# A change to a kernel

A Trainium2 kernel in raw Bass. Each change is traced through the code before it is run; then its result is given, and at the end why.

## The inputs

From the reference program:

~~~python
kernel_name = 'mk_xattn_seq_d2_seqx_r4_294ca2'
~~~

The reference program's inputs, by name, type and shape:

~~~text
x: float32 [16, 112, 320]
ctx_768: float32 [16, 375, 192]
L0_xattn_Wq: float32 [320, 320]
L0_xattn_Wk: float32 [192, 320]
L0_xattn_Wv: float32 [192, 320]
L0_xattn_Wq_ca: float32 [4, 320]
L0_xattn_Wk_ca: float32 [192, 320]
L0_xattn_Wv_ca: float32 [192, 320]
L0_xattn_Wout: float32 [320, 320]
L0_xattn_b_out: float32 [320]
L1_xattn_Wq: float32 [320, 320]
L1_xattn_Wk: float32 [192, 320]
L1_xattn_Wv: float32 [192, 320]
L1_xattn_Wo: float32 [320, 320]
L1_xattn_bo: float32 [320]
~~~

## The kernel

This version passes the check below. Parts that the changes do not touch are left out, as marked.

~~~python
from contextlib import ExitStack
import concourse.bass as bass
from concourse import mybir
F32 = mybir.dt.float32
F32R = mybir.dt.float32r
ALU = mybir.AluOpType
ACT = mybir.ActivationFunctionType
AX = mybir.AxisListType.X
B, SQ, HID = 16, 112, 320
SK, CAD, NTOK = 375, 192, 4
SKE = SK - NTOK
SKP = SK + 1
H0, D0 = 8, 40
H1, D1 = 20, 16
KC, NKC = 125, 3
P = 128
SCALE0 = float(D0) ** -0.5
SCALE1 = float(D1) ** -0.5
KV_COLS = 1344
W_K0, W_K1, W_V0, W_V1 = 0, 320, 704, 1024
C_KV = 0
C_WQ0 = 2 * KV_COLS
C_WQ1 = C_WQ0 + 3 * HID
C_WO1 = C_WQ1 + 3 * HID
C_WO0 = C_WO1 + 3 * HID
C_ALL = C_WO0 + 3 * HID
# ... lines 27 to 32 left out
MT_BUFS = 4
UNITS = [
    ([("V1_0", -1)], [("q1T_0", -1)], [("V1_1", -1)], [("W2", 1), ("PV2", 0)]),
    ([("q1T_1", -1), ("V1_2", -1)], [("q1T_2", -1)], [("q0", 1)], [("N1a", -2), ("K1_0", 0)]),
    ([("K1_1", 0)], [("S3", 0)], [("N1b", -2), ("S2_0", 1)], [("S2_1", 1)]),
    ([("K1_2", 0)], [("K0_0", 1)], [("hn1T", -2)], [("K0_1", 1)]),
    ([("K0_2", 1)], [("N0", 0), ("p3T", 0)], [("out1", -2)], [("q0T_0", 1)]),
    ([("hn0T", 0)], [("V0_0", 1), ("q0T_1", 1)], [("out0", 0)], [("T2_0", 1)]),
# ... lines 41 to 48 stand in the diff
            if 0 <= t + off < B and not (off == 1 and t < 0)]
ORDER = [(name, 0) for name in FIRST_UNITS] + [
    u for t in ITERATIONS for i in range(SLOTS) for phase in PHASES for u in units_of(t, i, phase)]
AT = {u: n for n, u in enumerate(ORDER)}
# ... lines 53 to 67 left out
def scored_at(t, i, before=0):
# ... lines 69 to 73 left out
def xattn_kernel(nc, xT, xpad, ctxT, caS, caT, w_all, w_ca, wqT, bd96, consts, bias, out):
    g_rows = nc.dram_tensor("g_rows", [B, 3, 32, HID], F32, kind="Internal").ap()
    with ExitStack() as ctx:
        def sb(name, shape, dt=F32):
            return ctx.enter_context(nc.sbuf_tensor(name, shape, dt))
        def sem(name):
            return ctx.enter_context(nc.semaphore(name))
        WH = sb("WH", [P, C_ALL], F32R)
        WL = sb("WL", [P, C_ALL], F32R)
        arena = sb("arena", [P, 4928])
        stage = sb("stage", [P, 4, NKC, SKP])
        PT = arena[:, 0:2688].rearrange("p (s k n) -> p s k n", s=2, k=NKC)
# ... lines 86 to 89 left out
        k0_stack = sb("k0_stack", [P, H0, SKP], F32R)
        k1_stack = [sb(f"k1_stack{i}", [P, H1 // 2, SKP], F32R) for i in range(2)]
        v0 = sb("v0", [P, NKC, H0 * 64])
        v1 = [sb(f"v1_{i}", [P, NKC, H1 * 32]) for i in range(2)]
        ctx_raw = sb("ctx_raw", [P, 2, SKP])
        ctx_hi = [sb(f"ctx_hi{i}", [P, 2, SKP], F32R) for i in range(2)]
        ctx_lo = [sb(f"ctx_lo{i}", [P, SKP], F32R) for i in range(2)]
        x_raw = sb("x_raw", [P, 3, SQ])
# ... lines 98 to 101 left out
        q1T = sb("q1T", [P, H1 // 2, 2, SQ], F32R)
        odd_rows = sb("odd_rows", [P, 1])
# ... lines 104 to 115 left out
        caT_sb = sb("caT_sb", [P, 2, B * NTOK])
        gst = sb("gst", [96, HID], F32R)
        ca_raw = sb("ca_raw", [96, SQ])
        ca_st = sb("ca_st", [96, SQ], F32R)
# ... lines 120 to 126 left out
        mask3 = cst[:, 136:160].rearrange("p (c h) -> p c h", c=3)
# ... lines 128 to 134 left out
        p3 = sb("p3", [SQ, H0, NTOK])
        p3w = sb("p3w", [SQ, 3, H0 * NTOK])
        p3T = sb("p3T", [96, SQ], F32R)
        negmax3 = sb("negmax3", [SQ, H0])
# ... lines 139 to 150 stand in the diff
                return kv[:, :, W_K0:W_K0 + HID] if i == 1 else kv[:, :, W_K1:KV_COLS]
            return whole[:, {0: slice(C_WQ0, C_WQ1), 2: slice(C_WQ1, C_WO0), 4: slice(C_WO0, C_ALL)}[i]].unsqueeze(1)
# ... lines 153 to 163 stand in the diff
        bankX = [ctx.enter_context(nc.psum_tensor(f"bankX{i}", [P, 512], F32)) for i in range(2)]
        bank_mT = bankO[0:GROUP, 0:SQ]
        gq_banks = [bankST[:, 2, :], bankO[:, :], bankS[:, 0, :], bankS[:, 1, :]]
        g_banks = [bankST[:, 0, :], bankST[:, 1, :], bankST[:, 2, :], bankO[:, :]]
        w_loaded = [sem(f"w_loaded{i}") for i in range(5)]
        w_ca_loaded = sem("w_ca_loaded")
        w_qT_loaded = sem("w_qT_loaded")
        bd_loaded = sem("bd_loaded")
        bias_loaded = sem("bias_loaded")
        const_loaded = sem("const_loaded")
        w_rounded = sem("w_rounded")
        w_split = sem("w_split")
        zeroed = sem("zeroed")
        q1T_zeroed = sem("q1T_zeroed")
        q1T_cleared = sem("q1T_cleared")
        q1T_rounded = sem("q1T_rounded")
        v_cleared = sem("v_cleared")
        token_done = sem("token_done")
        token_drained = sem("token_drained")
        gq_done = sem("gq_done")
        gq_drained = sem("gq_drained")
        g_done = sem("g_done")
        g_rounded = sem("g_rounded")
        g_split = sem("g_split")
        g_stored = sem("g_stored")
# ... lines 189 to 216 left out
        x_split = sem("x_split")
        ctx_split = sem("ctx_split")
# ... lines 219 to 227 left out
        p3_split = sem("p3_split")
        rec_done = sem("rec_done")
# ... lines 230 to 236 stand in the diff
            nch = 3 if r < 4 else 2
            moves = []
            for part, src in enumerate((k1_lo, k1_hi, k1_hi)):
                to = 64 * (r % 2) + D1 * part
                moves.append((k1_stack[b % 2][to:to + D1, r // 2:r // 2 + 4 * (nch - 1) + 1:4, :].bitcast(F32),
# ... lines 242 to 245 left out
        def _(sp):
# ... lines 247 to 250 left out
            def load_weights(i):
                sp.dma_start(raw_weights[i], weight_part(i, w_all)).then_inc(w_loaded[i], 16)
            def load_x(b):
                if b > 0:
                    sp.wait_ge(x_split, b)
                    sp.wait_ge(ca_split, b)
                    sp.wait_ge(unit_filled, filled("W2", b - 1))
                sp.dma_start(x_raw[:, :, :].rearrange("p c q -> p (c q)").unsqueeze(1), xT_cols[:, b:b + 1, :])\
                    .then_inc(x_loaded, 16)
                sp.dma_start(ca_raw[:, :].unsqueeze(1), caS_cols[:, b:b + 1, :]).then_inc(ca_loaded, 16)
            def load_ctx(b):
                if b > 0:
                    sp.wait_ge(ctx_split, b)
                sp.dma_start(ctx_raw[:, :, :].rearrange("p c n -> p (c n)").unsqueeze(1), ctx_cols[:, b:b + 1, :])\
                    .then_inc(ctx_loaded, 16)
            def load_xp(b):
                if b > 0:
                    sp.wait_ge(xb_ready, b)
                    sp.wait_ge(unit_filled, filled("PV2", b - 1))
# ... lines 270 to 276 stand in the diff
                for r in rs:
                    nch = 3 if r < 2 else 2
                    for part, src in enumerate((k0_lo, k0_hi, k0_hi)):
                        to = D0 * part
# ... lines 281 to 322 stand in the diff
                    load_x(t + 2)
                    load_ctx(t + 2)
# ... lines 325 to 330 left out
                if 0 <= t - 2:
                    sp.wait_ge(bank_drained[bank("out1", t - 2)], drained("out1", t - 2))
                    sp.dma_start(out[t - 2], x1b[t % 2][:, :]).then_inc(out_stored[t % 2], 16)
            for i in range(2):
                sp.wait_ge(out_stored[i], 16 * (B // 2))
        @block.gpsimd
        def _(pool):
            def rounded(hi, src):
                rows, cols = src.shape
                return nc.gpsimd.tensor_tensor(hi, src, one[0:rows, :].broadcast_to((rows, cols)), ALU.mult)
            def split_ca(b):
# ... lines 342 to 349 stand in the diff
                pool.wait_ge(x_loaded, 16 * (b + 1))
                pool.wait_ge(ca_split, b + 1)
# ... lines 352 to 383 stand in the diff
            def normalise2(b):
                pool.wait_ge(rsum2_done, b + 1)
                pool.wait_ge(w2_expanded if b == 0 else ctx_split, b + 1)
                nc.gpsimd.tensor_tensor(prob2[0:SQ], prob2[0:SQ],
                                        rsum2[:, :].unsqueeze(2).broadcast_to((SQ, H0, SQ)),
                                        ALU.mult).then_inc(prob2_ready, 1)
# ... lines 390 to 405 left out
            def stack_k1(b, rs):
                if b >= 2:
                    pool.wait_ge(st_done, NUMBER[1, b - 2, G1 - 1] + 1)
                pool.wait_ge(bank_drained[bank("K1_2", b)], drained("K1_2", b))
                for r in rs:
# ... lines 411 to 445 stand in the diff
                        nc.gpsimd.memset(v1[i][:, :, :].rearrange("p k (h d) -> p k h d", d=32)[:, :, :, D1:D1 + 1],
                                         1.0).then_inc(zeroed, 1)
# ... lines 448 to 459 left out
        def _(act):
            def round_weights(i):
                act.wait_ge(w_loaded[i], 16)
# ... lines 463 to 471 stand in the diff
                n = NUMBER[g]
                dst = PT[:, n % 2]
# ... lines 474 to 479 stand in the diff
                        .then_inc(exp_done, 1)
                else:
                    nc.scalar.activation(dst[0:KC], bankST[0:KC, :, 0:GROUP * SQ], ACT.Exp).then_inc(exp_done, 1)
            def place_m(g):
                layer, b, k = g
                n = NUMBER[g]
                src = mT[:, n % MT_BUFS, :].bitcast(F32)
                act.wait_ge(mT_copied, n + 1)
                if layer == 0:
                    act.dma_start(q0T[M_ROW0:M_ROW0 + 1, GROUP * k:GROUP * k + GROUP, :].bitcast(F32),
                                  src.unsqueeze(1)).then_inc(m0_placed, 16)
                else:
                    act.dma_start(q1T[M_ROW1:M_ROW1 + 1, 2 * k:2 * k + 2, :, :].bitcast(F32),
                                  src.unsqueeze(1)).then_inc(m1_placed, 16)
            def exps2(b, half):
                act.wait_ge(max2_done, 2 * b + half + 1)
                X = bankX[bank(f"S2_{half}", b)]
                for h in range(4 * half, 4 * half + 4):
                    last = nc.scalar.activation(prob2[0:SQ, h, :], X[0:SQ, (h % 4) * SQ:(h % 4 + 1) * SQ], ACT.Exp,
                                                bias=negmax2[:, h:h + 1], accum_out=sum2[:, h:h + 1])
                last.then_inc(bank_drained[bank(f"S2_{half}", b)], 1)
            def unit(name, b):
                X = bankX[bank(name, b)]
# ... lines 503 to 515 left out
                if kind == "K1":
# ... lines 517 to 519 left out
                    rows = P if i < 2 else 64
                    nc.scalar.activation(k1_hi[0:rows, i, :].bitcast(F32R), X[0:rows, 0:SKP], ACT.Copy)\
                        .then_inc(k1_rounded, 1)
                elif kind == "K0":
                    if i == 0 and b >= 1:
                        act.wait_ge(k0_stacked, 16 * DMAS_K0 * b)
                    rows = 120 if i < 2 else 80
                    nc.scalar.activation(k0_hi[0:rows, i, :].bitcast(F32R), X[0:rows, 0:SKP], ACT.Copy)\
# ... lines 528 to 534 stand in the diff
                                         X[0:KC, 0:HID].rearrange("p (h d) -> p h d", h=H0), ACT.Copy)\
                        .then_inc(free, 1)
                elif kind == "V1":
                    if i == 0 and b < 2:
                        act.wait_ge(zeroed, 6 + b)
# ... lines 540 to 544 left out
                elif kind == "q0":
                    if b == 0:
                        act.wait_ge(zeroed, 1)
                    dst = qn[:, 0:H0 * 120].rearrange("p (h a d) -> p h a d", h=H0, a=3)[:, :, 0:3:2, :]
                    src = X[0:SQ, 0:HID].rearrange("p (h d) -> p h d", h=H0).unsqueeze(2)
                    nc.scalar.activation(dst, src.broadcast_to((SQ, H0, 2, D0)), ACT.Copy, scale=SCALE0)\
                        .then_inc(q0_rounded, 1)
                elif kind == "q1":
                    dst = qn[:, :].rearrange("p (h a d) -> p h a d", h=H1, a=4)[:, :, 0:3:2, :]
                    src = X[0:SQ, 0:HID].rearrange("p (h d) -> p h d", h=H1).unsqueeze(2)
                    nc.scalar.activation(dst, src.broadcast_to((SQ, H1, 2, D1)), ACT.Copy, scale=SCALE1)\
                        .then_inc(q1_rounded, 1)
                elif kind == "q0T":
                    if b >= 1:
                        act.wait_ge(st_done, NUMBER[0, b - 1, i] + 1)
                    nc.scalar.activation(q0T[0:M_ROW0, 4 * i:4 * i + 4, :].rearrange("p h q -> p (h q)"),
                                         X[0:M_ROW0, 0:4 * SQ], ACT.Copy).then_inc(free, 1)
                elif kind == "q1T":
                    g = 4 if i < 2 else 2
                    if b == 0:
                        act.wait_ge(q1T_cleared, 1)
# ... lines 566 to 570 left out
                elif kind == "W2":
                    if b >= 1:
                        act.wait_ge(w2_expanded, b)
                    nc.scalar.activation(w2s[:, :], X[0:96, 0:SQ], ACT.Copy, scale=SCALE0).then_inc(w2_rounded, 1)
                elif kind == "T2":
                    nc.scalar.activation(prob2T[0:SQ, 4 * i:4 * i + 4, :].rearrange("p h q -> p (h q)"),
                                         X[0:SQ, 0:4 * SQ], ACT.Copy).then_inc(free, 1)
# ... lines 578 to 584 left out
                elif kind == "p3T":
                    nc.scalar.activation(p3T[:, :], X[0:96, 0:SQ], ACT.Copy).then_inc(free, 1)
            def round_p3(b):
                act.wait_ge(p3_ready, b + 1)
# ... lines 589 to 613 stand in the diff
                    for u in units_of(t, i, 0):
                        unit(*u)
# ... lines 616 to 623 left out
                    for phase in (2, 3):
                        for u in units_of(t, i, phase):
                            unit(*u)
# ... lines 627 to 653 stand in the diff
                nc.vector.tensor_scalar(gq[:, m, :].rearrange("p (b h k) -> p h b k", b=B, h=H0),
                                        gq_banks[m].rearrange("p (h b k) -> p h b k", h=H0, b=B), SCALE0, None,
# ... lines 656 to 664 stand in the diff
                                                      op1=ALU.subtract)
            def maximum(g, pair):
                layer, b, k = g
                n = NUMBER[g]
                keys = SKE if layer == 0 else SK
# ... lines 670 to 676 left out
            def copy_o(g):
# ... lines 678 to 680 left out
                if layer == 0:
                    dst, src = o0T[:, 2 * k:2 * k + 2, :].rearrange("p c q -> p (c q)"), bankO[:, 0:2 * SQ]
                else:
                    at = (2 + n % 2) * SQ
                    dst, src = o1T[:, k, :], bankO[:, at:at + SQ]
                nc.vector.tensor_copy(dst, src).then_inc(o_copied, 1)
            def normalised(name, b, dst, X, heads, width, d, rec, ready):
                dve.wait_ge(unit_filled, filled(name, b))
                src = X[0:SQ, 0:heads * width].rearrange("p (h w) -> p h w", h=heads)
                nc.vector.reciprocal(rec.unsqueeze(2), src[:, :, d:d + 1]).then_inc(rec_done, 1)
# ... lines 691 to 694 left out
            def unit(name, b):
                X = bankX[bank(name, b)]
# ... lines 697 to 699 left out
                if kind == "K1":
                    dve.wait_ge(k1_rounded, 3 * b + i + 1)
                    rows = P if i < 2 else 64
                    nc.vector.tensor_tensor(k1_lo[0:rows, i, :].bitcast(F32R), X[0:rows, 0:SKP],
                                            k1_hi[0:rows, i, :], ALU.subtract).then_inc(free, 1)
# ... lines 705 to 754 left out
                elif kind in ("hn0T", "hn1T", "x1T"):
# ... lines 756 to 759 left out
                    nc.vector.tensor_tensor(act_hi[64:128, 2, :], X[0:64, 2 * SQ:3 * SQ],
                                            act_hi[0:64, 2, :].bitcast(F32), ALU.subtract).then_inc(free, 1)
# ... lines 762 to 766 left out
            def reciprocal2(b):
                dve.wait_ge(bank_drained[bank("S2_0", b)], drained("S2_0", b))
                dve.wait_ge(bank_drained[bank("S2_1", b)], drained("S2_1", b))
                nc.vector.reciprocal(rsum2[:, :], sum2[:, :]).then_inc(rsum2_done, 1)
            def normalise3(b):
# ... lines 772 to 776 left out
                nc.vector.tensor_tensor(p3[:, :, :], p3[:, :, :],
                                        rsum3[:, :].unsqueeze(2).broadcast_to((SQ, H0, NTOK)), ALU.mult)\
                    .then_inc(p3_ready, 1)
            def split_p3(b):
                dve.wait_ge(p3_rounded, b + 1)
# ... lines 782 to 804 stand in the diff
                    if g:
                        maximum(g, 0)
                    for u in units_of(t, i, 0):
                        unit(*u)
# ... lines 809 to 827 left out
        def _(pe):
            pe.wait_ge(const_loaded, 16)
            def token_products():
                pe.wait_ge(w_ca_loaded, 32)
                for n in range(2):
                    for c in range(3):
                        m = P if c < 2 else 64
                        for a in range(2):
                            k = P if a == 0 else 64
                            last = nc.tensor.matmul(bankST[0:m, n, c * 64:c * 64 + 64],
                                                    wca[0:k, a, n * HID + c * P:n * HID + c * P + m],
                                                    caT_sb[0:k, a, :], start=(a == 0), stop=(a == 1))
                    last.then_inc(token_done, 1)
            spans = [(0, 0, 4, True, False), (1, 3, 4, False, True), (1, 4, 7, True, False), (2, 6, 7, False, True),
                     (2, 7, 8, True, True)]
            def query_keys(m):
                if m == 0:
                    pe.wait_ge(w_qT_loaded, 16)
                    pe.wait_ge(token_drained, 1)
                for c, h0, h1, start, stop in spans:
                    k = P if c < 2 else 64
                    cols = slice(h0 * B * NTOK, h1 * B * NTOK)
                    last = nc.tensor.matmul(gq_banks[m][:, cols], wqT_sb[0:k, c, m * P:m * P + P], k2bd[0:k, c, cols],
                                            start=start, stop=stop)
                last.then_inc(gq_done, 1)
            def out_values(m):
                if m == 0:
                    pe.wait_ge(w_loaded[4], 16)
# ... lines 856 to 865 stand in the diff
                    last = nc.tensor.matmul(dst, lhs, rhs, start=(n == 0), stop=(n == len(passes) - 1))
                return last
            def unit(name, b):
                X = bankX[bank(name, b)]
# ... lines 870 to 873 left out
                if kind in ("K0", "K1"):
                    hi, lo = ctx_hi[b % 2], ctx_lo[b % 2]
# ... lines 876 to 884 stand in the diff
                        (WH[:, a], hi[:, 0, :]), (WH[:, a], lo[:, :]), (WL[:, a], hi[:, 0, :]),
                        (WH[:, c], hi[:, 1, :]), (WL[:, c], hi[:, 1, :])])
                elif kind in ("V0", "V1"):
                    hi, lo = ctx_hi[b % 2], ctx_lo[b % 2]
                    at = W_V0 if kind == "V0" else W_V1
# ... lines 890 to 896 stand in the diff
                elif kind in ("q0", "q1", "out0", "out1"):
# ... lines 898 to 916 stand in the diff
                        hi, lo, w = act_hi, act_lo, C_WO1
                    w0, w1, w2 = (slice(w + HID * c, w + HID * c + HID) for c in range(3))
# ... lines 919 to 924 left out
                    last = in_parts(X[0:SQ, 0:HID], passes)
                elif kind == "q0T":
                    if i == 0:
                        pe.wait_ge(bank_drained[bank("q0", b)], drained("q0", b))
                    for h in range(4):
                        c = 120 * (4 * i + h)
                        last = nc.tensor.transpose(X[0:120, h * SQ:h * SQ + SQ],
                                                   qn[:, c:c + 120].bitcast(F32), ident[0:SQ, 0:SQ])
                elif kind == "q1T":
                    if i == 0:
                        pe.wait_ge(bank_drained[bank("q1", b)], drained("q1", b))
                    for g in range(4 if i < 2 else 2):
                        c = 128 * (4 * i + g)
                        last = nc.tensor.transpose(X[:, g * SQ:g * SQ + SQ],
                                                   qn[:, c:c + 128].bitcast(F32), ident[0:SQ, 0:SQ])
                elif kind in ("hn0T", "hn1T", "x1T"):
                    src, of = {"hn0T": (hn0, "N0"), "hn1T": (hn1, "N1b"), "x1T": (x1, "out0")}[kind]
# ... lines 942 to 1030 left out
            def shifted_scores(g):
# ... lines 1032 to 1053 left out
                last.then_inc(st_done, 1)
            def attend(g, transposed):
# ... lines 1056 to 1064 left out
                src = PT[:, n % 2]
# ... lines 1066 to 1069 left out
                for c, j in at_once:
                    h = GROUP * k + j
                    if layer == 0:
                        keys = KC if c < 2 else KC - NTOK
                        dst = bankO[64 * (j % 2):64 * (j % 2) + 64, (j // 2) * SQ:(j // 2 + 1) * SQ]
                        v = v0[0:keys, c, 64 * h:64 * h + 64]
                    else:
                        keys = KC
                        at = (2 + n % 2) * SQ
                        dst = bankO[32 * j:32 * j + 32, at:at + SQ]
                        v = v1[b % 2][0:keys, c, 32 * h:32 * h + 32]
# ... lines 1081 to 1099 stand in the diff
                    g, before, late = scored_at(t, i), scored_at(t, i, 1), scored_at(t, i, LAG)
                    if g:
                        scores(g, 0)
                    for u in units_of(t, i, 0):
                        unit(*u)
# ... lines 1105 to 1140 left out
    caT = np.zeros((128, 2, B * NTOK), f)
# ... lines 1142 to 1145 left out
        for at, m in ((W_K0, L0_xattn_Wk), (W_K1, L1_xattn_Wk), (W_V0, L0_xattn_Wv), (W_V1, L1_xattn_Wv)):
# ... lines 1147 to 1153 left out
    w_ca = np.zeros((128, 2, 2 * HID), f)
# ... lines 1155 to 1157 left out
    wqT = np.zeros((384, H0, 64), f)
    wqT[0:HID, :, 0:D0] = np.asarray(L0_xattn_Wq).T.reshape(HID, H0, D0)
    wqT = np.ascontiguousarray(wqT.reshape(3, 128, H0 * 64).transpose(1, 0, 2))
# ... lines 1161 to 1183 left out
~~~

## The check

Each version is built for the chip and then run in the instruction-level simulator with its race detector on. The run must end, and the outputs must be finite and agree with the reference within bounds. A version can fail by a data race, a semaphore race, a deadlock, NaN or inf, wrong values, a read of memory that it has not written, or a refusal by the build. The simulator fills memory that was never written with NaN and refuses most reads of bytes that still belong to an earlier tile.

## Change 1, to the kernel above

~~~diff
--- before.py
+++ after.py
@@ -41,8 +41,8 @@
     ([("x1T", 0)], [("V0_1", 1), ("T2_1", 1)], [("q1", 0)], [("V0_2", 1)]),
 ]
 PHASES = range(4)
-FIRST_UNITS = ["W2", "q0", "K0_0", "K0_1", "K0_2", "S2_0", "S2_1", "q0T_0", "q0T_1", "T2_0", "T2_1",
-               "V0_0", "V0_1", "V0_2"]
+FIRST_UNITS = ["K0_0", "K0_1", "K0_2", "W2", "q0", "S2_0", "S2_1", "q0T_0", "q0T_1", "V0_0", "V0_1", "V0_2", "T2_0",
+               "T2_1"]
 ITERATIONS = range(0, B + 2)
 def units_of(t, i, phase):
     return [(name, t + off) for name, off in UNITS[i][phase]
@@ -139,12 +139,12 @@
         sum3 = sb("sum3", [SQ, H0])
         rsum3 = sb("rsum3", [SQ, H0])
         wca = gq[:, 0:3, :].rearrange("p m n -> p (m n)")[:, 0:1280].rearrange("p (a n) -> p a n", a=2)
-        wqT_sb = arena[:, 0:1536].rearrange("p (c n) -> p c n", c=3)
+        wqT_sb = v0[:, :, :]
         stage_flat = stage[:, :, :, :].rearrange("p a c n -> p (a c n)")
         k2bd = v1[0][:, :, 0:512]
-        v2bd = v0[:, :, :]
-        g_hi, g_lo = (v1[i][:, 0:2, :].rearrange("p k n -> p (k n)").rearrange("p (m n) -> p m n", m=4)
-                      for i in range(2))
+        v2bd = v1[1][:, :, 0:512]
+        g_hi, g_lo = (k1_stack[0][:, :, :].rearrange("p h n -> p (h n)")[:, 4 * HID * i:4 * HID * i + 4 * HID]
+                      .rearrange("p (m n) -> p m n", m=4) for i in range(2))
         def weight_part(i, whole):
             if i in (1, 3):
                 kv = whole[:, C_KV:C_WQ0].rearrange("p (c n) -> p c n", c=2)
@@ -153,11 +153,13 @@
         raw_weights = [
             arena[:, 0:3 * HID].unsqueeze(1),
             arena[:, 3 * HID:5 * HID].rearrange("p (c n) -> p c n", c=2),
-            v1[1][:, :, :].rearrange("p k n -> p (k n)").unsqueeze(1),
+            arena[:, 0:6 * HID].unsqueeze(1),
             stage_flat[:, 0:2 * (KV_COLS - W_K1)].rearrange("p (c n) -> p c n", c=2),
-            arena[:, 5 * HID:8 * HID].unsqueeze(1),
+            stage_flat[:, 4 * HID:7 * HID].unsqueeze(1),
         ]
-        wo0_raw = arena[:, 5 * HID:8 * HID].rearrange("p (c n) -> p c n", c=3)
+        split_order = [1, 0, 3, 4, 2]
+        parts_split = {i: n + 1 for n, i in enumerate(split_order)}
+        wo0_raw = stage_flat[:, 4 * HID:7 * HID].rearrange("p (c n) -> p c n", c=3)
         bankS = ctx.enter_context(nc.psum_tensor("bankS", [P, 2, 512], F32))
         bankST = ctx.enter_context(nc.psum_tensor("bankST", [P, NKC, 512], F32))
         bankO = ctx.enter_context(nc.psum_tensor("bankO", [P, 512], F32))
@@ -230,7 +232,9 @@
         hn0_ready = sem("hn0_ready")
         hn1_ready = sem("hn1_ready")
         out_stored = [sem(f"out_stored{i}") for i in range(2)]
-        pool_chain = sem("pool_chain")
+        ca_rounded = sem("ca_rounded")
+        x_chain = sem("x_chain")
+        ctx_chain = sem("ctx_chain")
         splits = {u: n for n, u in enumerate(u for u in ORDER if u[0] in ("hn0T", "x1T", "hn1T"))}
         recips = {u: n for n, u in enumerate(u for u in ORDER if u[0] in ("N0", "N1a", "N1b"))}
         def k1_moves(b, r):
@@ -270,7 +274,7 @@
                 sp.dma_start(xp[:, :].unsqueeze(1), xp_cols[:, b:b + 1, :]).then_inc(xp_loaded, 16)
             def stack_k0(b, rs):
                 if b == 0:
-                    sp.wait_ge(zeroed, 4)
+                    sp.wait_ge(zeroed, 2)
                 else:
                     sp.wait_ge(st_done, NUMBER[0, b - 1, 1] + 1)
                 sp.wait_ge(bank_drained[bank("K0_2", b)], drained("K0_2", b))
@@ -281,42 +285,45 @@
                         sp.dma_start(k0_stack[to:to + D0, r:r + 3 * (nch - 1) + 1:3, :].bitcast(F32),
                                      src[D0 * r:D0 * r + D0, 0:nch, :]).then_inc(k0_stacked, 16)
             def stack_k1(b, rs):
-                if b == 0:
-                    sp.wait_ge(zeroed, 4)
-                elif b >= 2:
+                if b < 2:
+                    sp.wait_ge(zeroed, 5)
+                else:
                     sp.wait_ge(st_done, NUMBER[1, b - 2, G1 - 1] + 1)
                 sp.wait_ge(bank_drained[bank("K1_2", b)], drained("K1_2", b))
                 for r in rs:
                     for dst, src in k1_moves(b, r):
                         sp.dma_start(dst, src).then_inc(k1_stacked[b % 2], 16)
             sp.dma_start(cst[:, :], consts).then_inc(const_loaded, 16)
+            sp.dma_start(caT_sb[:, :, :], caT).then_inc(w_ca_loaded, 16)
+            sp.dma_start(wca, w_ca).then_inc(w_ca_loaded, 16)
+            load_weights(1)
+            load_ctx(0)
+            sp.dma_start(wqT_sb, wqT).then_inc(w_qT_loaded, 16)
             sp.dma_start(bd[:, :, :], bd96).then_inc(bd_loaded, 16)
             load_x(0)
             load_weights(0)
-            load_ctx(0)
-            load_weights(1)
-            sp.dma_start(caT_sb[:, :, :], caT).then_inc(w_ca_loaded, 16)
-            sp.dma_start(wca, w_ca).then_inc(w_ca_loaded, 16)
-            load_xp(0)
             load_weights(4)
             load_weights(3)
-            sp.wait_ge(w_split, 2)
-            sp.dma_start(wqT_sb, wqT).then_inc(w_qT_loaded, 16)
-            load_weights(2)
+            load_xp(0)
             sp.dma_start(bias_sb[:, :, :], bias).then_inc(bias_loaded, 16)
             load_ctx(1)
             load_x(1)
             stack_k0(0, range(3))
+            sp.wait_ge(w_split, 2)
+            load_weights(2)
             for m in range(4):
                 sp.wait_ge(g_split, m + 1)
-                for part, src in enumerate((g_lo, g_hi, g_hi)):
-                    sp.dma_start(g_rows[4 * m:4 * m + 4, part], src[:, m, :]).then_inc(g_stored, 16)
+                for j in range(2):
+                    rows = slice(4 * (2 * m + j), 4 * (2 * m + j) + 4)
+                    for part, src in enumerate((g_lo, g_hi, g_hi)):
+                        sp.dma_start(g_rows[:, part, rows, :],
+                                     src[64 * j:64 * j + 64, m, :].bitcast(F32)).then_inc(g_stored, 16)
             for t in ITERATIONS:
                 if t < B:
                     if t > 0:
                         sp.wait_ge(unit_filled, filled("out0", t - 1))
                     else:
-                        sp.wait_ge(g_stored, 16 * 12)
+                        sp.wait_ge(g_stored, 16 * 24)
                     sp.dma_start(gst[:, :].bitcast(F32), g_rows[t].rearrange("a r n -> (a r) n"))\
                         .then_inc(g_loaded, 16)
                 if t + 2 < B:
@@ -342,8 +349,10 @@
                 pool.wait_ge(ca_loaded, 16 * (b + 1))
                 if b > 0:
                     pool.wait_ge(unit_filled, filled("S2_1", b - 1))
-                rounded(ca_st[:, :], ca_raw[:, :]).then_inc(pool_chain, 1)
-                pool.wait_ge(pool_chain, 5 * b + 1)
+                else:
+                    pool.wait_ge(ctx_split, 1)
+                rounded(ca_st[:, :], ca_raw[:, :]).then_inc(ca_rounded, 1)
+                pool.wait_ge(ca_rounded, b + 1)
                 nc.gpsimd.tensor_tensor(ca_st[32:64, :], ca_raw[32:64, :], ca_st[32:64, :].bitcast(F32),
                                         ALU.subtract).then_inc(ca_split, 1)
             def split_x(b):
@@ -352,32 +361,32 @@
                 if b > 0:
                     pool.wait_ge(unit_filled, filled("q0", b - 1))
                 rounded(x_hi[:, :, :].rearrange("p c q -> p (c q)"),
-                        x_raw[:, :, :].rearrange("p c q -> p (c q)")).then_inc(pool_chain, 1)
-                pool.wait_ge(pool_chain, 5 * b + 2)
+                        x_raw[:, :, :].rearrange("p c q -> p (c q)")).then_inc(x_chain, 1)
+                pool.wait_ge(x_chain, 2 * b + 1)
                 nc.gpsimd.tensor_tensor(x_lo[:, :, :], x_raw[:, 0:2, :], x_hi[:, 0:2, :].bitcast(F32),
-                                        ALU.subtract).then_inc(pool_chain, 1)
-                pool.wait_ge(pool_chain, 5 * b + 3)
+                                        ALU.subtract).then_inc(x_chain, 1)
+                pool.wait_ge(x_chain, 2 * b + 2)
                 nc.gpsimd.tensor_tensor(x_hi[64:128, 2, :], x_raw[64:128, 2, :],
                                         x_hi[64:128, 2, :].bitcast(F32), ALU.subtract).then_inc(x_split, 1)
             def split_ctx(b):
                 pool.wait_ge(ctx_loaded, 16 * (b + 1))
-                pool.wait_ge(x_split, b + 1)
                 if b > 0:
+                    pool.wait_ge(x_split, b + 1)
                     pool.wait_ge(w2_expanded, b + 1)
                 if b >= 2:
                     pool.wait_ge(unit_filled, filled("V1_2", b - 2))
                 hi, lo = ctx_hi[b % 2], ctx_lo[b % 2]
                 rounded(hi[:, :, :].rearrange("p c n -> p (c n)"),
-                        ctx_raw[:, :, :].rearrange("p c n -> p (c n)")).then_inc(pool_chain, 1)
-                pool.wait_ge(pool_chain, 5 * b + 4)
+                        ctx_raw[:, :, :].rearrange("p c n -> p (c n)")).then_inc(ctx_chain, 1)
+                pool.wait_ge(ctx_chain, 2 * b + 1)
                 nc.gpsimd.tensor_tensor(lo[:, :], ctx_raw[:, 0, :], hi[:, 0, :].bitcast(F32),
-                                        ALU.subtract).then_inc(pool_chain, 1)
-                pool.wait_ge(pool_chain, 5 * b + 5)
+                                        ALU.subtract).then_inc(ctx_chain, 1)
+                pool.wait_ge(ctx_chain, 2 * b + 2)
                 nc.gpsimd.tensor_tensor(hi[64:128, 1, :], ctx_raw[64:128, 1, :],
                                         hi[64:128, 1, :].bitcast(F32), ALU.subtract).then_inc(ctx_split, 1)
             def expand_w2(b):
                 pool.wait_ge(bank_drained[bank("W2", b)], drained("W2", b))
-                pool.wait_ge(ctx_split if b == 0 else x_split, b + 1)
+                pool.wait_ge(x_split, b + 1)
                 nc.gpsimd.tensor_tensor(
                     w2bd[:, :, :], w2s[:, :].bitcast(F32).unsqueeze(1).broadcast_to((96, H0, SQ)),
                     mask96.unsqueeze(2).broadcast_to((96, H0, SQ)), ALU.mult).then_inc(w2_expanded, 1)
@@ -411,35 +420,35 @@
                     for dst, src in k1_moves(b, r):
                         pool.dma_start(dst, src).then_inc(k1_stacked_pool[b % 2], 16)
             nc.gpsimd.memset(qn[:, :].bitcast(F32), 0.0).then_inc(zeroed, 1)
+            nc.gpsimd.memset(k0_stack[:, :, :].bitcast(F32), 1.0).then_inc(zeroed, 1)
+            nc.gpsimd.memset(odd_rows[:, :], 1.0).then_inc(q1T_zeroed, 1)
+            pool.wait_ge(q1T_zeroed, 1)
+            nc.gpsimd.memset(odd_rows[0:64, :], 0.0).then_inc(q1T_zeroed, 1)
             pool.wait_ge(const_loaded, 16)
+            split_ctx(0)
             split_ca(0)
             split_x(0)
-            split_ctx(0)
             expand_w2(0)
-            for tile in (k0_stack, *k1_stack):
-                nc.gpsimd.memset(tile[:, :, :].bitcast(F32), 1.0).then_inc(zeroed, 1)
             normalise2(0)
+            pool.wait_ge(gq_done, 4)
+            nc.gpsimd.memset(v0[:, :, :], 0.0).then_inc(v_cleared, 1)
+            pool.wait_ge(v_cleared, 1)
+            nc.gpsimd.memset(v0[:, :, :].rearrange("p k (h d) -> p k h d", d=64)[:, :, :, D0:D0 + 1], 1.0)\
+                .then_inc(zeroed, 1)
+            nc.gpsimd.memset(q1T[:, :, :, :].bitcast(F32), 0.0).then_inc(q1T_cleared, 1)
             add_bias0(0)
             split_ca(1)
             split_x(1)
             pool.wait_ge(x_split, 2)
-            nc.gpsimd.memset(odd_rows[:, :], 1.0).then_inc(q1T_zeroed, 1)
-            pool.wait_ge(q1T_zeroed, 1)
-            nc.gpsimd.memset(odd_rows[0:64, :], 0.0).then_inc(q1T_zeroed, 1)
-            pool.wait_ge(q1T_zeroed, 2)
-            nc.gpsimd.memset(q1T[:, :, :, :].bitcast(F32), 0.0).then_inc(q1T_cleared, 1)
-            pool.wait_ge(g_done, 4)
-            nc.gpsimd.memset(v0[:, :, :], 0.0).then_inc(v_cleared, 1)
-            pool.wait_ge(v_cleared, 1)
-            nc.gpsimd.memset(v0[:, :, :].rearrange("p k (h d) -> p k h d", d=64)[:, :, :, D0:D0 + 1], 1.0)\
-                .then_inc(zeroed, 1)
             for t in ITERATIONS:
                 if t + 1 < B:
                     expand_w2(t + 1)
                     split_ctx(t + 1)
                 if t == 0:
-                    pool.wait_ge(g_stored, 16 * 12)
                     pool.wait_ge(ctx_split, 2)
+                    nc.gpsimd.memset(k1_stack[1][:, :, :].bitcast(F32), 1.0).then_inc(zeroed, 1)
+                    pool.wait_ge(g_stored, 16 * 24)
+                    nc.gpsimd.memset(k1_stack[0][:, :, :].bitcast(F32), 1.0).then_inc(zeroed, 1)
                     for i in range(2):
                         nc.gpsimd.memset(v1[i][:, :, :], 0.0).then_inc(v_cleared, 1)
                         pool.wait_ge(v_cleared, 2 + i)
@@ -463,9 +472,7 @@
                 nc.scalar.activation(weight_part(i, WH), raw_weights[i], ACT.Copy).then_inc(w_rounded, 1)
             def round_g(m):
                 act.wait_ge(g_done, m + 1)
-                if m == 0:
-                    act.wait_ge(gq_done, 4)
-                nc.scalar.activation(g_hi[:, m, :].bitcast(F32R), g_banks[m][:, 0:HID], ACT.Copy)\
+                nc.scalar.activation(g_hi[:, m, :], g_banks[m][:, 0:HID], ACT.Copy)\
                     .then_inc(g_rounded, 1)
             def exps(g):
                 layer, b, k = g
@@ -474,6 +481,8 @@
                 act.wait_ge(st_done, n + 1)
                 if n >= 2:
                     act.wait_ge(pv_done, n - 1)
+                else:
+                    act.wait_ge(w_split, 5)
                 if layer == 0:
                     nc.scalar.activation(dst[0:KC, 0:2, :], bankST[0:KC, 0:2, 0:GROUP * SQ], ACT.Exp)
                     nc.scalar.activation(dst[0:KC - NTOK, 2, :], bankST[0:KC - NTOK, 2, 0:GROUP * SQ], ACT.Exp)\
@@ -528,7 +537,7 @@
                         .then_inc(k0_rounded, 1)
                 elif kind == "V0":
                     if i == 0 and b == 0:
-                        act.wait_ge(zeroed, 5)
+                        act.wait_ge(zeroed, 3)
                     elif i == 0:
                         act.wait_ge(pv_done, NUMBER[0, b - 1, 1] + 1)
                     nc.scalar.activation(v0[0:KC, i, :].rearrange("p (h d) -> p h d", h=H0)[:, :, 0:D0],
@@ -589,25 +598,25 @@
                 src = p3[:, :, :].rearrange("p h n -> p (h n)").unsqueeze(1)
                 nc.scalar.activation(p3w[:, 0:3:2, :].bitcast(F32R), src.broadcast_to((SQ, 2, H0 * NTOK)), ACT.Copy)\
                     .then_inc(p3_rounded, 1)
+            round_weights(1)
             round_weights(0)
-            unit("W2", 0)
-            round_weights(1)
-            unit("q0", 0)
             for i in range(3):
                 unit(f"K0_{i}", 0)
-            exps2(0, 0)
-            exps2(0, 1)
+            unit("W2", 0)
+            unit("q0", 0)
+            unit("S2_0", 0)
+            unit("S2_1", 0)
+            round_weights(3)
             unit("q0T_0", 0)
             unit("q0T_1", 0)
-            round_weights(2)
-            unit("T2_0", 0)
-            unit("T2_1", 0)
-            round_weights(3)
-            round_weights(4)
             for m in range(4):
                 round_g(m)
             for i in range(3):
                 unit(f"V0_{i}", 0)
+            round_weights(4)
+            unit("T2_0", 0)
+            unit("T2_1", 0)
+            round_weights(2)
             for t in ITERATIONS:
                 for i in range(SLOTS):
                     late, before = scored_at(t, i, LAG), scored_at(t, i, 1)
@@ -627,27 +636,20 @@
         @block.vector
         def _(dve):
             def split_weights(i):
-                dve.wait_ge(w_rounded, {0: 1, 1: 2, 2: 3, 3: 4, 4: 5}[i])
+                dve.wait_ge(w_rounded, parts_split[i])
                 nc.vector.tensor_tensor(weight_part(i, WL), raw_weights[i], weight_part(i, WH).bitcast(F32),
                                         ALU.subtract).then_inc(w_split, 1)
-            def drain_token_products():
-                for n, dst in enumerate((k2bd, v2bd)):
+            def drain_token_products(n):
+                for dst in (k2bd, v2bd)[n:n + 1]:
                     dve.wait_ge(token_done, n + 1)
                     for c in range(3):
                         rows = P if c < 2 else 64
                         src = bankST[0:rows, n, c * 64:c * 64 + 64]
                         mask = mask3[0:rows, c, :]
-                        if n == 0:
-                            last = nc.vector.tensor_tensor(
-                                dst[0:rows, c].rearrange("p (h n) -> p h n", h=H0),
-                                src.unsqueeze(1).broadcast_to((rows, H0, B * NTOK)),
-                                mask.unsqueeze(2).broadcast_to((rows, H0, B * NTOK)), ALU.mult)
-                        else:
-                            last = nc.vector.tensor_tensor(
-                                dst[0:rows, c].rearrange("p (b h n) -> p b h n", b=B, h=H0),
-                                src.rearrange("p (b n) -> p b n", b=B).unsqueeze(2)
-                                .broadcast_to((rows, B, H0, NTOK)),
-                                mask.unsqueeze(1).unsqueeze(3).broadcast_to((rows, B, H0, NTOK)), ALU.mult)
+                        last = nc.vector.tensor_tensor(
+                            dst[0:rows, c].rearrange("p (h n) -> p h n", h=H0),
+                            src.unsqueeze(1).broadcast_to((rows, H0, B * NTOK)),
+                            mask.unsqueeze(2).broadcast_to((rows, H0, B * NTOK)), ALU.mult)
                     last.then_inc(token_drained, 1)
             def drain_query_keys(m):
                 dve.wait_ge(gq_done, m + 1)
@@ -656,9 +658,7 @@
                                         ALU.mult).then_inc(gq_drained, 1)
             def split_g(m):
                 dve.wait_ge(g_rounded, m + 1)
-                if m == 0:
-                    dve.wait_ge(w_split, 5)
-                nc.vector.tensor_tensor(g_lo[:, m, :].bitcast(F32R), g_banks[m][:, 0:HID], g_hi[:, m, :],
+                nc.vector.tensor_tensor(g_lo[:, m, :], g_banks[m][:, 0:HID], g_hi[:, m, :],
                                         ALU.subtract).then_inc(g_split, 1)
             def scaled_lo(dst, src, scale, hi):
                 return nc.vector.scalar_tensor_tensor(out=dst, in0=src, scalar=scale, in1=hi, op0=ALU.mult,
@@ -782,23 +782,23 @@
                 nc.vector.tensor_tensor(p3w[:, 1, :].bitcast(F32R), p3[:, :, :].rearrange("p h n -> p (h n)"),
                                         p3w[:, 0, :], ALU.subtract).then_inc(p3_split, 1)
             dve.wait_ge(const_loaded, 16)
-            split_weights(0)
-            unit("W2", 0)
+            drain_token_products(0)
             split_weights(1)
-            unit("q0", 0)
+            drain_token_products(1)
             for i in range(3):
                 unit(f"K0_{i}", 0)
+            unit("W2", 0)
+            split_weights(0)
+            for m in range(4):
+                drain_query_keys(m)
+            unit("q0", 0)
             unit("S2_0", 0)
             unit("S2_1", 0)
-            drain_token_products()
-            reciprocal2(0)
-            for m in range(4):
-                drain_query_keys(m)
-            split_weights(2)
             split_weights(3)
-            split_weights(4)
             for m in range(4):
                 split_g(m)
+            split_weights(4)
+            split_weights(2)
             for t in ITERATIONS:
                 for i in range(SLOTS):
                     g, before, late = scored_at(t, i), scored_at(t, i, 1), scored_at(t, i, LAG)
@@ -856,10 +856,14 @@
                     pe.wait_ge(token_drained, 2)
                 if m >= 2:
                     pe.wait_ge(gq_drained, m - 1)
-                for c in range(3):
-                    k = P if c < 2 else 64
-                    last = nc.tensor.matmul(g_banks[m][:, 0:HID], v2bd[0:k, c, m * P:m * P + P], wo0_raw[0:k, c, :],
-                                            start=(c == 0), stop=(c == 2))
+                pieces = [[c for c in range(3) if c * P < D0 * h + D0 and D0 * h < c * P + P] for h in (2 * m, 2 * m + 1)]
+                for n in range(max(len(cs) for cs in pieces)):
+                    for j, cs in enumerate(pieces):
+                        if n < len(cs):
+                            k, at = P if cs[n] < 2 else 64, 64 * (2 * m + j)
+                            last = nc.tensor.matmul(g_banks[m][64 * j:64 * j + 64, 0:HID],
+                                                    v2bd[0:k, cs[n], at:at + 64], wo0_raw[0:k, cs[n], :],
+                                                    start=(n == 0), stop=(n == len(cs) - 1))
                 last.then_inc(g_done, 1)
             def in_parts(dst, passes):
                 for n, (lhs, rhs) in enumerate(passes):
@@ -876,9 +880,9 @@
                     if kind == "K0" and i == 0:
                         pe.wait_ge(ctx_split, b + 1)
                         if b == 0:
-                            pe.wait_ge(w_split, 2)
+                            pe.wait_ge(w_split, parts_split[1])
                     if kind == "K1" and i == 0 and b == 0:
-                        pe.wait_ge(w_split, 4)
+                        pe.wait_ge(w_split, parts_split[3])
                     at, m = (W_K1 + P * i, P) if kind == "K1" else (W_K0 + 120 * i, 120 if i < 2 else 80)
                     a, c = slice(at, at + m), slice(KV_COLS + at, KV_COLS + at + m)
                     last = in_parts(X[0:m, 0:SKP], [
@@ -890,7 +894,7 @@
                     a, c = slice(at, at + HID), slice(KV_COLS + at, KV_COLS + at + HID)
                     k = slice(KC * i, KC * i + KC)
                     if kind == "V0" and b == 0 and i == 0:
-                        pe.wait_ge(w_split, 4)
+                        pe.wait_ge(w_split, parts_split[3])
                     last = in_parts(X[0:KC, 0:HID], [
                         (hi[:, 0, k], WH[:, a]), (lo[:, k], WH[:, a]), (hi[:, 0, k], WL[:, a]),
                         (hi[:, 1, k], WH[:, c]), (hi[:, 1, k], WL[:, c])])
@@ -898,19 +902,19 @@
                     if kind == "q0":
                         pe.wait_ge(x_split, b + 1)
                         if b == 0:
-                            pe.wait_ge(w_split, 1)
+                            pe.wait_ge(w_split, parts_split[0])
                         hi, lo, w = x_hi, x_lo, C_WQ0
                     elif kind == "q1":
                         pe.wait_ge(bank_drained[bank("x1T", b)], drained("x1T", b))
                         if b == 0:
-                            pe.wait_ge(w_split, 3)
+                            pe.wait_ge(w_split, parts_split[2])
                         hi, lo, w = act_hi, act_lo, C_WQ1
                     elif kind == "out0":
                         pe.wait_ge(bank_drained[bank("hn0T", b)], drained("hn0T", b))
                         pe.wait_ge(bank_drained[bank("p3T", b)], drained("p3T", b))
                         pe.wait_ge(g_loaded, 16 * (b + 1))
                         if b == 0:
-                            pe.wait_ge(w_split, 5)
+                            pe.wait_ge(w_split, parts_split[4])
                         hi, lo, w = act_hi, act_lo, C_WO0
                     else:
                         pe.wait_ge(bank_drained[bank("hn1T", b)], drained("hn1T", b))
@@ -1081,19 +1085,24 @@
                     last = nc.tensor.matmul(dst, v, src[0:keys, c, SQ * j:SQ * j + SQ], start=(c == 0),
                                             stop=(c == NKC - 1))
                 last.then_inc(pv_done, 1)
-            for name in FIRST_UNITS[:7]:
-                unit(name, 0)
             token_products()
+            query_keys(0)
+            for i in range(3):
+                unit(f"K0_{i}", 0)
+            unit("W2", 0)
+            for m in range(1, 4):
+                query_keys(m)
+            unit("q0", 0)
+            unit("S2_0", 0)
+            unit("S2_1", 0)
+            for m in range(4):
+                out_values(m)
             unit("q0T_0", 0)
             unit("q0T_1", 0)
-            for m in range(4):
-                query_keys(m)
+            for i in range(3):
+                unit(f"V0_{i}", 0)
             unit("T2_0", 0)
             unit("T2_1", 0)
-            for m in range(4):
-                out_values(m)
-            for i in range(3):
-                unit(f"V0_{i}", 0)
             attended = transposed = 0
             for t in ITERATIONS:
                 for i in range(SLOTS):
~~~

### Trace

1. The diff, in order.
   - FIRST_UNITS is reordered, which changes ORDER and therefore bank numbering.
   - Aliases: wqT_sb moves to v0, v2bd to v1[1], and g_hi/g_lo to k1_stack[0].
   - raw_weights[2] moves to arena 0:1920. raw_weights[4] and wo0_raw move to stage_flat 1280:2240. split_order and parts_split are new.
   - pool_chain becomes ca_rounded, x_chain and ctx_chain.
   - SP: `zeroed` thresholds are 2 and 5, the load order is new, and g_rows is stored in 24 DMAs.
   - Pool: ctx is split first, the memsets move, and v0 is cleared after gq_done 4.
   - ACT: g_hi is used without bitcast, exps wait on w_split 5, V0 waits on zeroed 3, and the prologue order changes.
   - DVE: drain_token_products takes n and uses one layout; the split order changes.
   - PE: out_values works by head halves, the parts_split waits are new, and the prologue order changes.

2. Weight counts. ACT rounds 1, 0, 3, 4, 2 and DVE splits 1, 0, 3, 4, 2. `parts_split = {1:1, 0:2, 3:3, 4:4, 2:5}`. Each split waits on w_rounded at its own position: split_weights(3) waits for 3, split_weights(2) for 5. PE waits are K0 at 1, q0 at 2, K1 and V0 at 3, out0 at 4, q1 at 5. The numbers agree with the queue order.

3. Chains on Pool. For ca, b=0 waits 1 and b=1 waits 2, with one increment per b. For x, b=0 waits 1 then 2, and b=1 waits 3 then 4, with two increments per b. ctx runs the same way. Each semaphore is raised by Pool alone and waited for before the next dependent instruction, so the stale read that the Trainium skill's GPSIMD page describes between cores does not arise here.

4. `zeroed` order: qn 1, k0_stack 2, v0 ones column 3, k1_stack[1] 4, k1_stack[0] 5, then v1 6 and 7. stack_k0 asks for 2, V0 for 3, stack_k1 for 5 when b < 2, and V1 for 6+b. These match.

5. wqT in v0: v0 is [128, 3, 512], exactly the shape of wqT. Pool clears it after `pool.wait_ge(gq_done, 4)`, when the last query_keys matmul has read it. Its load is the first write printed for v0. Closed.

6. v2bd in v1[1] and the g path. v2bd columns are now (h, b n), 64 per head. out_values(m) puts head 2m+j on partitions 64j..64j+63, with j=0 covering quadrants 0-1 and j=1 quadrants 2-3. Could the interleaved start flags clear one another? The Trainium skill's PSUM page gives the zero region as the bank times the quadrants written, so the two groups are independent. Head 3 (rows 120..159) takes chunks 0 and 1, head 6 (240..279) chunks 1 and 2, and head 7 (280..319) chunk 2 with k=64. The stores send 64 rows (b, n) to g_rows[:, part, 4h:4h+4], giving 4·2·3 = 24 DMAs, and both waits ask for 16·24. The layout is consistent.

7. g_hi/g_lo in k1_stack[0]: 10·376 = 3760 columns, of which 2·1280 = 2560 are used. The memset of k1_stack[0] follows g_stored 384. split_g reads g_hi as F32R without a bitcast; the values were already rounded by ACT and the element size is the same, so no printed line makes that a different number.

8. Arena: part 0 uses 0:960 and part 1 uses 960:1600. Part 2 uses 0:1920 and is loaded after `sp.wait_ge(w_split, 2)`, which covers the splits of 1 and 0. PT is arena 0:2688, and the first two exps now wait for w_split 5. Closed.

9. Stage: are parts 3 and 4 disjoint? `raw_weights[3]` is `stage_flat[:, 0:2 * (KV_COLS - W_K1)]`. KV_COLS = 1344 and W_K1 = 320, so it spans 0:2048. `raw_weights[4]` is `stage_flat[:, 4 * HID:7 * HID]`, that is 1280:2240. The two share columns 1280..2047, 768 fp32 columns on all partitions. Before the change part 4 sat in arena 1600:2560, away from stage.

10. Does anything order the two? SP issues
    `load_weights(4)`
    `load_weights(3)`
    back to back, and load_weights is only `sp.dma_start(raw_weights[i], ...).then_inc(w_loaded[i], 16)`, with no wait. Each raises its own semaphore, and nothing makes the second wait for the first. The Trainium skill's DMA page says that two DMAs through the same engine or queue are not ordered in their writes and that only a completion semaphore gives order. So two writes to the same SBUF bytes are unordered on every schedule.

11. Readers of the shared bytes: round_weights(3) waits for w_loaded[3] only. out_values(0) waits for w_loaded[4] and reads wo0_raw at 1280:2240, with no printed wait for part 3. Even with one DMA landing last, one of the two weights is overwritten in 1280..2047: Wo0 columns or the tail of the K1/V weights would be wrong. Wrong values would thus follow the race. No later wait can rescue the bytes, since both loads complete before either is fully consumed.

12. Remaining places. The PE prologue runs token_products, query_keys(0), K0 and W2, then query_keys(1..3); DVE drains in the same sequence, with split_weights(0) in between, which ACT reaches through round_weights(0) early. No cycle shows in the printed lines. wca sits in gq columns 0:1280, and token_done precedes its overwrite by the drains, through token_drained 1 and gq_done; the second token product follows in PE order before query_keys(0).

13. Ranking: the overlap of steps 9 and 10 is certain on every schedule and occurs in the opening loads, before any output exists. The corrupted weights would come second. No build refusal or hang was found in the printed lines. The forecast is a data race between the part 4 and part 3 loads in stage.

Verdict before the run: it fails with a data race (chance of passing: 4 in 100).

### Result

The version failed with a data race.

~~~text
RaceCondition: Single-core race (core 0)
WRITE(stage) without proper synchronization with prior op WRITE(stage) that updates w_loaded4 to 16, but this WRITE only waited on w_loaded4 >= 0. Both are SDMA packets (numbered per (queue, engine) ring, over the whole run, in the order their producers registered them): prior is packets on HWDGE queue of SP (qSPDynamicHW) engines 0,1,2,3,4,5,6,7,8,9,10,11,12,13,14,15 (#10 on engine 0); current is packets on HWDGE queue of SP (qSPDynamicHW) engines 0,1,2,3,4,5,6,7,8,9,10,11,12,13,14,15 (#11 on engine 0): same ring (engine 0), but no packet from #10 up to (not including) #11 carries DMB or WB,  [cut]
Prior Instruction I-62 :  SP DMACopy out=[dt.float32@stage_set+1280:[[4512, 128], [1, 960]]] in=[dt.float32@in_w_all_set+5568:[[6528, 128], [1, 960]]] queue=qSPDynamicHW mode=Copy oob_is_err=True cce_op=AluOpType.bypass single_packet=False ant_dge_precooked=True  update:S[w_loaded4]+=16
Current Instruction I-63 :  SP DMACopy out=[dt.float32@stage_set:[[4512, 128], [1024, 2], [1, 1024]]] in=[dt.float32@in_w_all_set+320:[[6528, 128], [1344, 2], [1, 1024]]] queue=qSPDynamicHW mode=Copy oob_is_err=True cce_op=AluOpType.bypass single_packet=False ant_dge_precooked=True  update:S[w_loaded3]+=16
~~~

## Trying a fix

Steps 9 and 10 found it: I-62 (w_loaded4) writes stage from 1280, I-63 (w_loaded3) columns 0:2048, unordered; the ring reason is cut. Part 4 needs idle bytes: k1_stack[1], memset after w_split 4. Likely also missing: printed calls reaching reciprocal2(0) and exps2 for normalise2(0).

~~~diff
--- before.py
+++ after.py
@@ -156,9 +156,9 @@
             arena[:, 0:6 * HID].unsqueeze(1),
             stage_flat[:, 0:2 * (KV_COLS - W_K1)].rearrange("p (c n) -> p c n", c=2),
-            stage_flat[:, 4 * HID:7 * HID].unsqueeze(1),
+            k1_stack[1][:, :, :].rearrange("p h n -> p (h n)")[:, 0:3 * HID].bitcast(F32).unsqueeze(1),
         ]
         split_order = [1, 0, 3, 4, 2]
         parts_split = {i: n + 1 for n, i in enumerate(split_order)}
-        wo0_raw = stage_flat[:, 4 * HID:7 * HID].rearrange("p (c n) -> p c n", c=3)
+        wo0_raw = raw_weights[4][:, 0, :].rearrange("p (c n) -> p c n", c=3)
         bankS = ctx.enter_context(nc.psum_tensor("bankS", [P, 2, 512], F32))
         bankST = ctx.enter_context(nc.psum_tensor("bankST", [P, NKC, 512], F32))
@@ -447,4 +447,5 @@
                 if t == 0:
                     pool.wait_ge(ctx_split, 2)
+                    pool.wait_ge(w_split, parts_split[4])
                     nc.gpsimd.memset(k1_stack[1][:, :, :].bitcast(F32), 1.0).then_inc(zeroed, 1)
                     pool.wait_ge(g_stored, 16 * 24)
@@ -605,6 +606,6 @@
             unit("W2", 0)
             unit("q0", 0)
-            unit("S2_0", 0)
-            unit("S2_1", 0)
+            exps2(0, 0)
+            exps2(0, 1)
             round_weights(3)
             unit("q0T_0", 0)
@@ -795,4 +796,5 @@
             unit("S2_0", 0)
             unit("S2_1", 0)
+            reciprocal2(0)
             split_weights(3)
             for m in range(4):
~~~

Part 4 takes 960 of 3760 columns in k1_stack[1], which no printed line touches before its memset. That memset now follows w_split 4, hence both conversions and, through g_done, g_rounded and split_g, the matmuls on wo0_raw. Pool supplies zeroed 3 earlier, so the wait closes no cycle. Restoring exps2 and reciprocal2(0) repeats calls of the passing prologue and should prevent a likely stall at rsum2_done. Left-out loop code and the many moved aliases remain the risk. Chance of passing: 66 in 100.

The patched version was refused by the build.

~~~text
DOES NOT COMPILE: [INTERNAL_ERROR] [NCC_INLA001] Unhandled exception with message: === BIR verification failed ===
Reason: Instruction output is consumed by FP32r matmult I-6402 but is not rounded to FP32r
Instruction: I-62
Opcode: DMACopy
Instruction Source: (DMACopy: I-62)Source Kernel "kernel:"File "kernel.py",line 256
Output index: 0
Argument AP:
Access Pattern: [[3760,128],[1,960]]
Offset: 0
Memory Location: {k1_stack1}@SB<0,119232>(128x15040)#Internal DebugInfo: <k1_stack1||[128, 10, 376]>
[cut]
~~~

### A second try, on top of the first

The first try read the race rightly, but its patch fell short: its new home for part 4 was refused by the build, so nothing ran. I-62, the load from line 256, writes 960 raw columns into k1_stack1, and the FP32r matmul I-6402 is named as a consumer; DMA-copied weights are not rounded to FP32r. A repair has to supply plain F32 storage that is not in use. Arena columns 5 * HID to 8 * HID, 1600:2560, held part 4 in the passing kernel, and wqT no longer lies there. Parts 0 and 1 end at 1600, but part 2 now covers 0:1920, so columns 1600:1920 are shared. Part 2 is split last, so its load can wait for w_split 4 instead of 2. The wait in k1_stack's memset then goes.

~~~diff
--- before.py
+++ after.py
@@ -156,5 +156,5 @@
             arena[:, 0:6 * HID].unsqueeze(1),
             stage_flat[:, 0:2 * (KV_COLS - W_K1)].rearrange("p (c n) -> p c n", c=2),
-            k1_stack[1][:, :, :].rearrange("p h n -> p (h n)")[:, 0:3 * HID].bitcast(F32).unsqueeze(1),
+            arena[:, 5 * HID:8 * HID].unsqueeze(1),
         ]
         split_order = [1, 0, 3, 4, 2]
@@ -310,5 +310,5 @@
             load_x(1)
             stack_k0(0, range(3))
-            sp.wait_ge(w_split, 2)
+            sp.wait_ge(w_split, parts_split[4])
             load_weights(2)
             for m in range(4):
@@ -447,5 +447,4 @@
                 if t == 0:
                     pool.wait_ge(ctx_split, 2)
-                    pool.wait_ge(w_split, parts_split[4])
                     nc.gpsimd.memset(k1_stack[1][:, :, :].bitcast(F32), 1.0).then_inc(zeroed, 1)
                     pool.wait_ge(g_stored, 16 * 24)
~~~

Part 4 returns to F32 bytes that the build accepted before. Part 2's load follows the fourth split; DVE reaches that only after split_g, whose g_rounded waits follow g_done, so the matmuls on wo0_raw have finished too. The first exps still wait for w_split 5, which protects PT. Reaching w_split 4 needs zeroed 3 and V0, neither of which needs a later SP load, so no cycle appears. Left-out loop code and the other moved aliases have still not been tested. Chance of passing: 70 in 100.

The patched version passed the check.

The pass confirms that part 4, back in `arena`, ends the race and avoids the refused FP32r write. It was not run on a chip. The patch cures the fault, but gives up part 4's move into `stage` and part 2's load at `w_split` 2; the `g_rows` stores queue behind that later load. Restoring `exps2` guessed at left-out lines. It is not proven necessary. The second try's "`wqT` no longer lies there" is inexact: in the starting kernel `wqT_sb` took `arena` 0:1536, so it never shared 1600:2560.

## Why change 1 failed

The rule that decides is the one on the Trainium skill's DMA page: writes of two DMAs on one queue are ordered only by a completion semaphore. In the starting kernel no such wait was needed, because part 4 lay in `arena` 1600 to 2559, apart from `stage`.

A chip would be harmed: besides the unordered writes, one buffer cannot keep both weights in those 768 columns (not run).

The trace in hindsight. The forecast was right, by the true cause. Steps 9 and 10 decided it.

Step 12, "No cycle shows in the printed lines", and, as to the hang, step 13's "No build refusal or hang was found" are false. The change removed `reciprocal2(0)` from the DVE prologue. Pool's `normalise2(0)` waits `rsum2_done` 1 before `zeroed` 3; ACT's V0_0 waits for that before `round_weights(4)`; DVE stands at `split_weights(4)` for `w_rounded` 4, ahead of its loop. Unless a left-out line makes the call, that hangs (not run); the patched version restores `reciprocal2(0)`.

Step 12's "DVE drains in the same sequence" is inexact: PE runs `query_keys(0)` before K0, while DVE drains it after W2 and `split_weights(0)`.

To carry over. When load targets move into a shared buffer, work out each alias's column range and check every pair loaded without a completion wait between them. Where two ranges overlap, the later load must also follow the last read of the earlier one's data. When a prologue is reordered, check that each semaphore waited on still has its first increment.
